# A change to a kernel

A Trainium2 kernel in raw Bass. Each change is traced through the code before it is run; then its result is given, and at the end why.

## The inputs

The reference program's inputs, by name, type and shape:

~~~text
x: float32 [3125, 32]
src: int32 [100000]
dst: int32 [100000]
edge_attr_16: float32 [100000, 16]
L0_gnn_kernel: float32 [16, 1024]
L0_gnn_bias: float32 [1024]
L1_gnn_W1: float32 [48, 48]
L1_gnn_b1: float32 [48]
L1_gnn_W2: float32 [32, 48]
L1_gnn_b2: float32 [32]
~~~

## The kernel

This version passes the check below. Parts that the changes do not touch are left out, as marked.

~~~python
from contextlib import ExitStack
import concourse.bass as bass
import numpy as np
from concourse import mybir
F32 = mybir.dt.float32
F32R = mybir.dt.float32r
BF16 = mybir.dt.bfloat16
I16 = mybir.dt.int16
U8 = mybir.dt.uint8
I32 = mybir.dt.int32
ALU = mybir.AluOpType
ACT = mybir.ActivationFunctionType
AX = mybir.AxisListType
EDGE_TILE = 125
GROUP_TILES = 4
GROUP = EDGE_TILE * GROUP_TILES
SUPER_GROUPS = 2
SUPER = GROUP * SUPER_GROUPS
NODE_TILE = 128
BANK = 512
SPLIT = 2
PARTS = 3
HALVES = 2
QUARTERS = 4
WINDOW_NODES = NODE_TILE // SPLIT
SPAN = BANK - WINDOW_NODES
PIECE = EDGE_TILE
PIECES = SUPER // PIECE
CLOSE_CHUNKS = 2
CLOSE_ROWS = CLOSE_CHUNKS * 128
BONDS_AT = (48, 64, 0, 96)
EARLY_SUPERS = 8
BOND_SEGMENTS = 8
# ... lines 34 to 38 left out
    return isinstance(s, int) and s == 0
def times(s, slot):
    return s // 2 + 1 if isinstance(s, int) else (s - slot) // 2 + 1
def paired_loop(engine, count, body):
    body(0, 0)
    body(1, 1)
# ... lines 45 to 52 stand in the diff
    HID = w1_node.shape[1]
    TILES = E // EDGE_TILE
    GROUPS = E // GROUP
    SUPERS = E // SUPER
    NODE_TILES = -(-N // NODE_TILE)
    FULL = N // NODE_TILE
    TAIL = N - FULL * NODE_TILE
    NODES = NODE_TILES * NODE_TILE
    HALF_TILES = -(-NODE_TILES // HALVES)
    HALF_NODES = HALF_TILES * NODE_TILE
    QUARTER_NODES = NODES // QUARTERS
    TABLE_TILES = HALVES * HALF_TILES
    CHUNKS = BOND * D // 128
    ROW = BOND + 1
    CLOSE_NODES = CLOSE_ROWS // ROW
    COLS = PARTS * D + 1
    ACC_BANKS = -(-(NODES - WINDOW_NODES) // SPAN)
    ROWS_DST, ROWS_SRC = range(2)
    top = ExitStack()
    def sb(ctx, name, shape, dt):
        return ctx.enter_context(nc.sbuf_tensor(name, shape, dt))
    def pb(ctx, name, shape, dt=F32):
        return ctx.enter_context(nc.psum_tensor(name, shape, dt))
    def sem(name):
        return top.enter_context(nc.semaphore(name))
    row_table = nc.dram_tensor("row_table", (2, E), I16, kind="Internal").ap()
    near_table = nc.dram_tensor("near_table", (1, E), U8, kind="Internal").ap()
    half_table = nc.dram_tensor("half_table", (2, HALVES, E), BF16, kind="Internal").ap()
    edge_table = nc.dram_tensor("edge_table", (NODES * ROW, D), F32, kind="Internal").ap()
    bond_parts_dram = nc.dram_tensor("bond_parts_dram", (SPLIT * BOND, E), F32, kind="Internal").ap()
    hidden_table = nc.dram_tensor("hidden_table", (NODES, HID), F32, kind="Internal").ap()
    low_dram = nc.dram_tensor("low_dram", (1, GROUPS), F32, kind="Internal").ap()
    first_dram = nc.dram_tensor("first_dram", (1, GROUPS), I32, kind="Internal").ap()
    piece_first_dram = nc.dram_tensor("piece_first_dram", (1, E // PIECE), I32, kind="Internal").ap()
    spread_dram = nc.dram_tensor("spread_dram", (1, GROUPS), F32, kind="Internal").ap()
    piece_spread_dram = nc.dram_tensor("piece_spread_dram", (1, E // PIECE), F32, kind="Internal").ap()
# ... lines 89 to 95 stand in the diff
    dst_near_col = sb(top, "dst_near_col", [EDGE_TILE, TILES], F32)
    first = sb(top, "first", [1, GROUPS], I32)
# ... lines 98 to 118 stand in the diff
        for half in range(HALVES):
            high, low, whole = pair_views(half)
            step(vec.tensor_copy(high, whole))
            step(vec.tensor_tensor(low, whole, high, ALU.subtract))
    with ExitStack() as ctx:
        PREP = GROUPS // 2
        PER = GROUPS // PREP
# ... lines 126 to 128 left out
        pick_16 = sb(ctx, "pick_16", [PREP, 2, PER * GROUP], I16)
        near_8 = sb(ctx, "near_8", [PREP, PER * GROUP], U8)
        halves = sb(ctx, "halves", [PREP, 2, HALVES, PER * GROUP], BF16)
# ... lines 132 to 144 left out
        col_i = sb(ctx, "col_i", [EDGE_TILE, 2, TILES], I32)
        col_f = sb(ctx, "col_f", [EDGE_TILE, TILES], F32)
        quarter = sb(ctx, "quarter", [EDGE_TILE, TILES], F32)
        above = sb(ctx, "above", [EDGE_TILE, TILES], F32)
        low_wide = sb(ctx, "low_wide", [EDGE_TILE, GROUPS], F32)
        spread_row = sb(ctx, "spread_row", [1, GROUPS], F32)
# ... lines 151 to 172 stand in the diff
        nodes_loaded = sem("nodes_loaded")
        consts_loaded = sem("consts_loaded")
        tiles_known = sem("tiles_known")
# ... lines 176 to 182 stand in the diff
        edge_stored = sem("edge_stored")
        consts_high = sem("consts_high")
        prep_stored = sem("prep_stored")
        rows_stored = sem("rows_stored")
        near_loaded = sem("near_loaded")
        prep_step = sem("prep_step")
        early_loaded = sem("early_loaded")
        early_split = sem("early_split")
        early_stored = sem("early_stored")
# ... lines 192 to 220 stand in the diff
                sp.wait_ge(prep_stored, 80)
# ... lines 222 to 269 stand in the diff
                    act.wait_ge(edge_made, h + 1)
                    nc.scalar.activation(edge_rows[:, h, :].rearrange("p (a r) -> p a r", a=2), edge_ps[:, h % EDGE_PS, :, 0:ROW * D // 2],
                                         ACT.Copy).then_inc(edge_copied, 1)
                    if (h + 1) % STORE_TILES == 0:
                        tiles = slice(h + 1 - STORE_TILES, h + 1)
                        act.wait_ge(edge_copied, h + 1)
                        act.dma_start(edge_table.rearrange("(h p r) d -> p h (r d)", p=NODE_TILE, r=ROW)[:, tiles, :], edge_rows[:, tiles, :]).then_inc(edge_stored, 16)
# ... lines 277 to 285 stand in the diff
            def _(dve):
                done = [0]
                def step(instruction):
                    done[0] += 1
                    instruction.then_inc(prep_step, 1)
                    dve.wait_ge(prep_step, done[0])
# ... lines 292 to 296 left out
                step(v.tensor_tensor(piece_spread[:, :], piece_high[:, :], piece_low[:, :], ALU.subtract))
                step(v.tensor_scalar(piece_first_i[:, :], piece_low[:, :], float(ROW), None, ALU.mult))
# ... lines 299 to 302 left out
                step(v.tensor_tensor(spread[:, :], high[:, :], low[:, :], ALU.subtract))
                step(v.scalar_tensor_tensor(out=column[:, :], in0=bank[:, :], scalar=float(WINDOW_NODES), in1=low[:, :], op0=ALU.mult, op1=ALU.add))
# ... lines 305 to 308 left out
                step(v.scalar_tensor_tensor(out=pick_16[:, :, :], in0=half_f[:, :, :], scalar=-float(HALF_NODES), in1=rows_f[:, :, :],
                                            op0=ALU.mult, op1=ALU.add))
                for p in range(PREP_PIECES):
                    at = slice(p * PIECE, (p + 1) * PIECE)
                    step(v.tensor_scalar(near_8[:, at], rows_f[:, 0, at], piece_low[:, p:p + 1], None, ALU.subtract))
                v.sem_inc(rows_ready, 1)
# ... lines 315 to 324 left out
                dve.wait_ge(near_loaded, 80)
                step(v.tensor_tensor(dst_near_col[:, :].rearrange("p (g t) -> p g t", g=GROUPS),
                                     dst_col[:, :].rearrange("p (g t) -> p g t", g=GROUPS),
                                     low_wide[:, :].unsqueeze(2).to_broadcast([EDGE_TILE, GROUPS, GROUP_TILES]), ALU.subtract))
                step(v.tensor_reduce(widest[:, :], spread_row[:, :], AX.X, ALU.max))
                step(v.tensor_scalar(is_near[:, :], widest[:, :], float(WINDOW_NODES - 1), None, ALU.is_le))
# ... lines 331 to 337 stand in the diff
                        step(v.tensor_copy(w1_edge_parts[rows, 0:HID], w_edge_high[rows, :]))
                    else:
                        step(v.tensor_tensor(w1_edge_parts[rows, 0:HID], w_edge_f[rows, :], w_edge_high[rows, :], ALU.subtract))
    messages = sb(top, "messages", [EDGE_TILE, TILES, D], F32)
    def far_parts(ctx, name, index, bond, bond_whole, turned, turned_ps, send_ps, spread_ps, index_loaded, bond_loaded, bond_stored, bond_cleared,
                  bond_high, bond_split, slot_free, turned_done, turned_copied, send_done, send_copied, store_bonds, load_bonds, store_last_bonds, bond_low):
        POOL_PICKS = (0,)
        VECTOR_PICKS = [h for h in range(HALF_TILES) if h not in POOL_PICKS]
# ... lines 346 to 350 left out
        outer = sb(ctx, name("outer"), [128, 2, CHUNKS, GROUP], F32)
        raw = sb(ctx, name("raw"), [128, SUPER], F32)
        gather_ps = spread_ps[:, 0:SUPER_GROUPS, :]
        bond_ps = spread_ps[:, SUPER_GROUPS:SUPER_GROUPS + CHUNKS, :]
# ... lines 355 to 373 left out
        def pick_before(s, h):
            slot = pick_slot(h)
            earlier = [g for g in range(h) if pick_slot(g) == slot]
            if earlier:
                return s * HALF_TILES + earlier[-1] + 1
            return s * HALF_TILES - HALF_TILES + max(g for g in range(HALF_TILES) if pick_slot(g) == slot) + 1
        def sync_part(sp):
            def body(s, slot):
# ... lines 382 to 387 left out
                sp.dma_start(index[:, slot, :], row_table[ROWS_DST:ROWS_DST + 1, bass.ds(start, SUPER)].partition_broadcast(128)).then_inc(index_loaded[slot], 16)
# ... lines 389 to 396 left out
                for half in range(HALVES):
                    sp.dma_start(mask[half * 64:half * 64 + 64, slot, :],
                                 half_table[0, half:half + 1, bass.ds(start, SUPER)].partition_broadcast(64)).then_inc(mask_loaded[slot], 16)
            paired_loop(sp, SUPERS, body)
            store_last_bonds(sp)
        def vector_part(dve):
            def picks(s, slot):
                dve.wait_ge(index_loaded[slot], times(s, slot) * 16)
                for h in VECTOR_PICKS:
                    wait(dve, pick_used, pick_before(s, h))
                    nc.vector.tensor_scalar(pick[:, pick_slot(h), :], index[:, slot, :], node_id[:, h:h + 1], None, ALU.is_equal).then_inc(pick_ready, 1)
# ... lines 408 to 418 left out
            def groups(s, slot):
# ... lines 420 to 422 left out
            def step(instruction):
                made[0] += 1
                instruction.then_inc(pairs_made, 1)
                dve.wait_ge(pairs_made, made[0])
# ... lines 427 to 429 left out
        def scalar_part(act):
# ... lines 431 to 443 left out
            def bond_parts(s, slot):
                act.wait_ge(bond_loaded[slot], times(s, slot) * 16 * SPLIT)
                wait(act, bond_spread, s * (2 * SUPER_GROUPS) - 2 * SUPER_GROUPS)
                wait(act, bond_stored[slot], times(s, slot) * 16 - 16)
                nc.scalar.activation(bond[:, slot, :], bond_whole[:, slot, :], ACT.Copy).then_inc(bond_high, 1)
# ... lines 449 to 472 left out
        def tensor_part(pe):
            H = HALF_TILES
            def gather(s, slot):
                if first_use(s):
                    pe.wait_ge(pairs_made, 2 * HALVES)
# ... lines 478 to 492 left out
            def turn_bias(s):
                wait(pe, turned_copied, s)
                pe.wait_ge(x_copied, s * 2 + 2)
                turn(bias_sb[:, :], x_sb[:, :, :], True, False).then_inc(bias_done, 1)
            def turn_outer(s, j):
                pe.wait_ge(outer_done, s * 4 + j + 3)
                turn(kernel_sb[:, 2 * j, :], outer[:, :, 2 * j, :], False, False)
                turn(kernel_sb[:, 2 * j + 1, :], outer[:, :, 2 * j + 1, :], False, j == 1).then_inc(turned_done, 1)
# ... lines 501 to 531 left out
        def pool_part(pool):
            def first_pick(s, slot):
# ... lines 534 to 536 left out
                nc.gpsimd.tensor_scalar(pick[:, pick_slot(0), :], index[:, slot, :], node_id[:, 0:1], None, ALU.is_equal).then_inc(first_ready, 1)
            def clear_half(s, slot):
                pool.wait_ge(mask_loaded[slot], times(s, slot) * 16 * HALVES)
# ... lines 540 to 558 left out
    def message_stage():
        ctx = ExitStack()
# ... lines 561 to 578 left out
        def store_bonds(sp, s, slot, start):
# ... lines 580 to 582 left out
            sp.dma_start(bond_parts_dram[:, bass.ds(start, SUPER)], bond[at:at + SPLIT * BOND, slot, :].bitcast(F32)).then_inc(bond_stored[slot], 16)
        def load_bonds(sp, slot, start):
            for at in BONDS_AT[:SPLIT]:
                sp.dma_start(bond_whole[at:at + BOND, slot, :], bond_rows[:, bass.ds(start, SUPER)]).then_inc(bond_loaded[slot], 16)
# ... lines 587 to 591 left out
        def bond_low(slot):
            low = bond[64:128, slot, :]
            nc.gpsimd.tensor_tensor(low, bond_whole[64:128, slot, :], low, ALU.subtract).then_inc(bond_split, 1)
        far_ctx = ExitStack()
        index = sb(far_ctx, name("index"), [128, 2, SUPER], I16)
        bond = sb(far_ctx, name("bond"), [128, 2, SUPER], F32R)
# ... lines 598 to 643 left out
        def sync_close(sp):
            def edges(s, pair):
# ... lines 646 to 651 left out
                if not early(s, TABLE_SLOTS):
                    sp.wait_ge(product_done, s * CLOSE_CHUNKS - (TABLE_SLOTS - 2) * CLOSE_CHUNKS)
                    sp.sem_inc(slot_free, 1)
                sp.dma_start(bonds[0:SPLIT * BOND, pair, :, :].rearrange("b s e -> b (s e)").bitcast(F32), bond_parts_dram[:, bass.ds(start, 2 * SUPER)]).then_inc(bond_loaded[pair], 16)
                sp.dma_start(near[:, pair * 2:pair * 2 + 2, :], near_table[0:1, bass.ds(start, 2 * SUPER)].partition_broadcast(128)
                             ).then_inc(index_loaded[pair], 16)
            def body(s, slot):
                if slot % 2 == 0:
                    edges(s, slot // 2)
                if not early(s, TABLE_SLOTS):
                    sp.wait_ge(turned_done, s * CLOSE_CHUNKS - (TABLE_SLOTS - 1) * CLOSE_CHUNKS)
# ... lines 663 to 665 left out
        def vector_close(dve):
            def body(s, slot):
                dve.wait_ge(index_loaded[slot // 2], rounds(s, slot) * 16)
                for c in range(CLOSE_CHUNKS):
                    dve.wait_ge(spread_done, s * CLOSE_CHUNKS + c + 1)
# ... lines 671 to 679 left out
        def scalar_close(act):
            def copy_turned(s, slot):
                act.wait_ge(turned_done, s * CLOSE_CHUNKS + CLOSE_CHUNKS)
# ... lines 683 to 709 left out
        def tensor_close(pe):
# ... lines 711 to 715 left out
            def turn(s, slot, c):
                to = turn_bank(slot)[:, 0:SUPER_GROUPS * EDGE_TILE]
# ... lines 718 to 729 left out
            def body(s, slot):
                pe.wait_ge(bond_loaded[slot // 2], rounds(s, slot) * 16)
                for c in range(CLOSE_CHUNKS):
                    if not early(s, 1):
                        pe.wait_ge(product_done, s * CLOSE_CHUNKS - CLOSE_CHUNKS + c + 1)
# ... lines 735 to 747 left out
            for c in range(CLOSE_CHUNKS):
                pe.wait_ge(product_done, (SUPERS - 1) * CLOSE_CHUNKS + c + 1)
                turn(SUPERS - 1, last_slot, c)
            send(SUPERS - 1, 1)
        def pool_close(pool):
            nc.gpsimd.memset(bonds[:, :, :, :].bitcast(F32), 0.0).then_inc(ones_set, 1)
            pool.wait_ge(ones_set, 1)
            nc.gpsimd.memset(bonds[SPLIT * BOND:SPLIT * BOND + 1, :, :, :].bitcast(F32), 1.0).then_inc(ones_set, 1)
            by_segment = lambda a: a.rearrange("b (s c) -> s b c", s=BOND_SEGMENTS)
            def load(i):
                start = EARLY_SUPERS * SUPER + i * CHUNK
                pool.dma_start(chunk_whole[:, :], by_segment(bond_rows[:, bass.ds(start, CHUNK)])).then_inc(chunk_loaded, 16)
            def split(i):
                start = EARLY_SUPERS * SUPER + i * CHUNK
                pool.wait_ge(high_done, i + 1)
                nc.gpsimd.tensor_tensor(chunk_low[:, :], chunk_whole[:, :], chunk_high[:, :], ALU.subtract).then_inc(low_done, 1)
                pool.wait_ge(low_done, i + 1)
                pool.sem_inc(chunk_ready, 1)
                for part, of in ((bond_parts_dram[0:BOND, :], chunk_high), (bond_parts_dram[BOND:, :], chunk_low)):
                    pool.dma_start(by_segment(part[:, bass.ds(start, CHUNK)]), of[:, :].bitcast(F32)).then_inc(chunk_stored, 16)
# ... lines 768 to 813 left out
    def source_stage():
        ctx = ExitStack()
        BATCH = 8
# ... lines 817 to 847 left out
        with inner, nc.Block() as block:
            @block.scalar
            def _(act):
# ... lines 851 to 858 left out
                def end(s, n):
# ... lines 860 to 874 left out
            def _(dve):
                def low(s, slot):
                    dve.wait_ge(high_done, s + 1)
                    nc.vector.tensor_tensor(parts[:, slot % 2, :, D:2 * D], messages[:, bass.ds(s * BATCH, BATCH), :], parts[:, slot % 2, :, 0:D],
                                            ALU.subtract).then_inc(low_done, 1)
                def mask(s, slot):
                    shape = [EDGE_TILE, BATCH, QUARTERS, SPLIT * D]
                    dve.wait_ge(low_done, s + 1)
                    wait(dve, place_used, s * BATCH - (SLOTS - 1) * BATCH)
                    nc.vector.tensor_tensor(masked[:, slot % SLOTS, :, :, :], parts[:, slot % 2, :, :].unsqueeze(2).to_broadcast(shape),
                                            quarter_mask[:, bass.ds(s * BATCH, BATCH), :].unsqueeze(3).to_broadcast(shape), ALU.mult).then_inc(masked_done, 1)
# ... lines 886 to 948 left out
        TURN_TILES = 128 // D
# ... lines 950 to 964 left out
        with ctx, nc.Block() as block:
# ... lines 966 to 982 left out
            def _(sp):
                sp.wait_ge(blocks_cleared, 1)
                for i in range(TURN_TILES):
                    sp.dma_start(w1_blocks[i * D:(i + 1) * D, i, :], w1_node).then_inc(w1_loaded, 16)
# ... lines 987 to 992 left out
            def _(pe):
# ... lines 994 to 1002 left out
                for b in range(2):
                    for g in range(b * BANK_TURNS, min((b + 1) * BANK_TURNS, TURNS)):
                        of = node_feats[:, turn_start(g):turn_start(g) + TURN_TILES, :].rearrange("p h d -> p (h d)")
# ... lines 1006 to 1018 left out
            def _(dve):
                v = nc.vector
                done = [0]
                def step(instruction):
                    done[0] += 1
                    instruction.then_inc(node_step, 1)
                    dve.wait_ge(node_step, done[0])
                v.tensor_copy(by_half(sums[:, 1, :]), sums_ps[:, 1, :, 0:HALF_QUARTER]).then_inc(sums_copied, 1)
                for b in range(2):
                    dve.wait_ge(nodes_summed, b + 1)
                    at = slice(b * BANK_TILES, min((b + 1) * BANK_TILES, NODE_TILES))
                    of = node_ps[:, b, 0:(at.stop - at.start) * D].rearrange("p (h d) -> p h d", d=D)
# ... lines 1031 to 1034 left out
    def hidden_stage():
        ctx = ExitStack()
# ... lines 1037 to 1046 left out
        bond = sb(ctx, name("bond"), [128, 2, 2, SUPER], F32R)
# ... lines 1048 to 1095 left out
        with ctx, nc.Block() as block:
            @block.sync
            def _(sp):
                def body(s, slot):
# ... lines 1100 to 1105 left out
                    sp.dma_start(index[:, slot, :], row_table[ROWS_SRC:ROWS_SRC + 1, bass.ds(start, SUPER)].partition_broadcast(128)).then_inc(index_loaded[slot], 16)
# ... lines 1107 to 1110 left out
                    for at, of in BOND_COPIES:
                        sp.dma_start(bond[at:at + of.shape[0], LOOKED_UP, slot, :].bitcast(F32), of[:, bass.ds(second, SUPER)]).then_inc(bond_loaded[LOOKED_UP][slot], 16)
                    wait(sp, gather_ready, s - 1)
                    sp.sem_inc(slot_free, 1)
                    for half in range(HALVES):
                        sp.dma_start(mask[half * 64:half * 64 + 64, slot, :],
                                     half_table[1, half:half + 1, bass.ds(start, SUPER)].partition_broadcast(64)).then_inc(mask_loaded[slot], 16)
                    wait(sp, hidden_done, (in_turn(PICKED, s - 2) + 1) * SUPER_GROUPS)
                    sp.sem_inc(slot_free, 1)
                    for at, of in BOND_COPIES:
                        sp.dma_start(bond[at:at + of.shape[0], PICKED, slot, :].bitcast(F32), of[:, bass.ds(start, SUPER)]).then_inc(bond_loaded[PICKED][slot], 16)
                sp.dma_start(src_id[:, :], src_cols[:, FIRST_LOOKED_UP:TILES]).then_inc(src_loaded, 16)
                looped(sp, body)
            @block.gpsimd
            def _(pool):
                nc.gpsimd.memset(bond[:, :, :, :].bitcast(F32), 0.0).then_inc(bond_cleared, 1)
# ... lines 1127 to 1136 left out
            def _(dve):
                def clear_half(s, slot):
                    dve.wait_ge(pick_used, s * HALF_TILES + HALF_TILES)
                    dve.wait_ge(mask_loaded[slot], times(s, slot) * 16 * HALVES)
# ... lines 1141 to 1144 left out
                def body(s, slot):
                    dve.wait_ge(index_loaded[slot], times(s, slot) * 16)
                    for n, h in enumerate(VECTOR_PICKS):
# ... lines 1148 to 1150 left out
                        nc.vector.tensor_scalar(pick[:, pick_slot(h), :], index[:, slot, :], node_id[:, h:h + 1], None, ALU.is_equal).then_inc(pick_ready, 1)
# ... lines 1152 to 1154 left out
            def _(act):
                def distance(s, slot, n):
# ... lines 1157 to 1159 left out
                    nc.scalar.activation(pick[:, pick_slot(h), :], index[:, slot, :], ACT.Abs, bias=node_id[:, h:h + 1], scale=-1.0).then_inc(distance_ready, 1)
                def end(s, n):
# ... lines 1162 to 1164 left out
                def relu(kind, s, k):
                    act.wait_ge(hidden_done, in_turn(kind, s) * SUPER_GROUPS + k + 1)
                    wait(act, turned_done, in_turn(kind, s))
                    nc.scalar.activation(hidden[0:HID, k, :], hidden_ps[0:HID, k, 0:GROUP], ACT.Relu, bias=b1_sb[:, 0:1]).then_inc(relu_done, 1)
# ... lines 1169 to 1266 left out
    def target_stage():
        ctx = ExitStack()
        name = lambda n: f"dst_{n}"
        RING = 5
        BATCH = 40
# ... lines 1272 to 1293 left out
        def vector_part(dve, near):
            def low_parts(s, slot):
                dve.wait_ge(middle_done, s + 1)
                nc.vector.tensor_tensor(parts[:, slot, :, 2 * D:3 * D], rest[:, slot, :, :], parts[:, slot, :, D:2 * D],
                                        ALU.subtract).then_inc(parts_ready, 1)
            def rest_parts(s, slot):
                dve.wait_ge(high_done, s + 1)
                nc.vector.tensor_tensor(rest[:, slot, :, :], messages[:, bass.ds(s * BATCH, BATCH), :], parts[:, slot, :, 0:D],
                                        ALU.subtract).then_inc(rest_done, 1)
# ... lines 1303 to 1310 left out
            def body_far(s, slot):
                rest_parts(s, slot)
                low_parts(s, slot)
                for t in range(BATCH):
                    q = s * BATCH + t
                    wait(dve, parts_free, q + 1 - RING)
                    nc.vector.tensor_scalar(place[:, t % RING, :], node_iota[:, :], dst_col[:, bass.ds(q, 1)], None, ALU.is_equal).then_inc(place_ready, 1)
# ... lines 1318 to 1352 left out
        with inner, nc.Block() as block:
            @block.gpsimd
            def _(pool):
                nc.gpsimd.memset(parts[:, :, :, COLS - 1:COLS], 1.0).then_inc(ones_set, 1)
# ... lines 1357 to 1390 left out
        with ctx, nc.Block() as block:
            @block.scalar
            def _(act):
                for b in range(0, ACC_BANKS, 2):
                    n = SPAN if b < ACC_BANKS - 1 else NODES - b * SPAN
                    nc.scalar.activation(sums[:, b * SPAN:b * SPAN + n], sums_ps[:, b * BANK:b * BANK + n], ACT.Copy).then_inc(sums_copied, 1)
# ... lines 1397 to 1399 left out
            def _(pe):
                pe.wait_ge(node_step, 1)
                for half in range(2):
                    to, n = node_sums(half)
                    if half:
                        pe.wait_ge(node_step, 2)
                    for h in range(n):
                        tile = half * HALF + h
                        last = nc.tensor.matmul(to[:, h, :], sums[:, tile * NODE_TILE:(tile + 1) * NODE_TILE], sum_parts_sb[:, :], start=True, stop=True)
                    last.then_inc(nodes_summed, 1)
            @block.vector
            def _(dve):
                v = nc.vector
                done = [0]
                def step(instruction):
                    done[0] += 1
                    instruction.then_inc(node_step, 1)
                    dve.wait_ge(node_step, done[0])
                for b in range(1, ACC_BANKS, 2):
                    n = SPAN if b < ACC_BANKS - 1 else NODES - b * SPAN
                    v.tensor_copy(sums[:, b * SPAN:b * SPAN + n], sums_ps[:, b * BANK:b * BANK + n]).then_inc(sums_copied, 1)
                dve.wait_ge(sums_copied, ACC_BANKS)
                start = sums[:, SPAN:ACC_BANKS * SPAN].rearrange("c (b n) -> c b n", n=SPAN)[:, :, 0:WINDOW_NODES]
                step(v.tensor_tensor(start, start, sums_ps[:, 0:(ACC_BANKS - 1) * BANK].rearrange("c (b n) -> c b n", n=BANK)[:, :, SPAN:BANK], ALU.add))
                wide = lambda a: a.unsqueeze(2).to_broadcast([128, NODE_TILES, D])
                for half in range(2):
                    of, n = node_sums(half)
                    at = slice(half * HALF, half * HALF + n)
                    dve.wait_ge(nodes_summed, half + 1)
                    v.tensor_scalar(count[:, at], of[:, :, D], 1.0, None, ALU.max)
                    step(v.tensor_copy(value[:, at, :], of[:, :, 0:D]))
                step(v.reciprocal(count[:, :], count[:, :]))
                step(v.tensor_tensor(value[:, :, :], value[:, :, :], wide(count[:, :]), ALU.mult))
                step(v.tensor_tensor(value[:, :, :], value[:, :, :], b2_sb[:, :].unsqueeze(1).to_broadcast([128, NODE_TILES, D]), ALU.add))
                step(v.tensor_scalar(value[:, :, :], value[:, :, :], 0.0, None, ALU.max))
                step(v.tensor_tensor(value[:, :, :], value[:, :, :], node_feats[:, 0:NODE_TILES, :], ALU.add))
                normalize(dve, step, 1, value, square, stat, root, variance_done, root_done)
                v.sem_inc(sums_done, 1)
            @block.sync
            def _(sp):
                sp.wait_ge(sums_done, 1)
                sp.dma_start(out[0:FULL * NODE_TILE, :].rearrange("(h p) d -> p h d", p=NODE_TILE), node_feats[:, 0:FULL, :]).then_inc(stored, 16)
                sp.dma_start(out[FULL * NODE_TILE:N, :], node_feats[0:TAIL, FULL, :]).then_inc(stored, 16)
# ... lines 1443 to 1447 left out
    top.close()
def laid_out(x, src, dst, edge_attr_16, L0_gnn_kernel, L0_gnn_bias, L1_gnn_W1, L1_gnn_b1, L1_gnn_W2, L1_gnn_b2):
    a = {k: np.asarray(v) for k, v in locals().items()}
    x, src, dst, bond = a["x"], a["src"], a["dst"], a["edge_attr_16"]
    D, E, BOND = x.shape[1], src.shape[0], bond.shape[1]
    nodes = -(-x.shape[0] // NODE_TILE) * NODE_TILE
    row = np.arange(BOND * D) // D
    spread_bond = (np.arange(BOND)[:, None] == row[None, :]).reshape(BOND, -1, 128)
    spread_x = np.arange(128)[:, None] % D == np.arange(128)[None, :] % D
    kernel, bias = a["L0_gnn_kernel"].reshape(BOND, D, D), a["L0_gnn_bias"].reshape(D, D)
    node_kernel = np.concatenate([kernel.transpose(2, 0, 1), bias.T[:, None, :]], axis=1)
    close_row = np.arange(128)[:, None] * CLOSE_CHUNKS + np.arange(CLOSE_CHUNKS)[None, :]
    spread_close = np.arange(BOND + 1)[:, None, None] == close_row.T[None, :, :] % (BOND + 1)
    column = np.arange(128)
    sum_quarters = (column // (SPLIT * D) * D + column % D)[:, None] == np.arange(2 * D)[None, :]
# ... lines 1463 to 1482 stand in the diff
    from concourse.bass_utils import run_bass_kernel_spmd
    arrays = laid_out(**inputs)
    nc = bacc.Bacc("TRN2", target_bir_lowering=False, num_devices=1)
    args = {n: nc.dram_tensor(n, v.shape, mybir.dt.from_np(v.dtype), kind="ExternalInput").ap() for n, v in arrays.items()}
    out = nc.dram_tensor("out", arrays["x"].shape, F32, kind="ExternalOutput").ap()
    gnn_program(nc, **args, out=out)
    r = run_bass_kernel_spmd(nc, [arrays], core_ids=[0])
    return r.results[0]["out"]
~~~

## The check

Each version is built for the chip and then run in the instruction-level simulator with its race detector on. The run must end, and the outputs must be finite and agree with the reference within bounds. A version can fail by a data race, a semaphore race, a deadlock, NaN or inf, wrong values, a read of memory that it has not written, or a refusal by the build. The simulator fills memory that was never written with NaN and refuses most reads of bytes that still belong to an earlier tile.

## Change 1, to the kernel above

~~~diff
--- before.py
+++ after.py
@@ -45,8 +45,8 @@
     with engine.Fori(1, count // 2) as r:
         body(r * 2, 0)
         body(r * 2 + 1, 1)
-def gnn_program(nc, x, src_rows, dst_rows, src_cols, dst_cols, bond_rows, edge_kernel, edge_bias, w1_node, w1_edge,
-                b1, w2, b2, x_cols, node_kernel, node_row, node_col, close_col, span_starts, spread_bond, spread_close, spread_x, sum_quarters, sum_parts, identity, out):
+def gnn_program(nc, x, src_rows, dst_rows, src_cols, dst_cols, bond_rows, w1_node, consts, shapes,
+                node_row, x_tiles, node_kernel, span_starts, out):
     N, D = x.shape
     E = src_rows.shape[0]
     BOND = bond_rows.shape[0]
@@ -89,7 +89,6 @@
     node_feats = sb(top, "node_feats", [128, TABLE_TILES, D], F32)
     pair_parts = sb(top, "pair_parts", [128, HALF_TILES, HALVES, SPLIT, D], F32R)
     node_iota = sb(top, "node_iota", [EDGE_TILE, NODES], I16)
-    node_id = sb(top, "node_id", [128, HALF_TILES], F32)
     src_quarter_col = sb(top, "src_quarter_col", [EDGE_TILE, TILES], F32)
     src_quarter = sb(top, "src_quarter", [EDGE_TILE, TILES], BF16)
     dst_col = sb(top, "dst_col", [EDGE_TILE, TILES], F32)
@@ -98,21 +97,21 @@
     piece_first = sb(top, "piece_first", [1, E // PIECE], I32)
     is_close = sb(top, "is_close", [1, 1], I32)
     is_near = sb(top, "is_near", [1, 1], I32)
-    kernel_sb = sb(top, "kernel_sb", [128, CHUNKS, D], F32)
-    bias_sb = sb(top, "bias_sb", [128, D], F32)
     w1_node_parts = sb(top, "w1_node_parts", [128, SPLIT, 128], F32R)
     w1_edge_parts = sb(top, "w1_edge_parts", [128, 128], F32R)
-    close_node = sb(top, "close_node", [128, CLOSE_CHUNKS], F32)
     spread_close_sb = sb(top, "spread_close_sb", [128, CLOSE_CHUNKS, 128], F32R)
-    b1_sb = sb(top, "b1_sb", [HID, 1], F32)
-    w2_sb = sb(top, "w2_sb", [128, D], F32)
-    b2_sb = sb(top, "b2_sb", [128, D], F32)
     spread_bond_sb = sb(top, "spread_bond_sb", [128, CHUNKS, 128], F32R)
     spread_x_sb = sb(top, "spread_x_sb", [128, 128], F32R)
-    sum_quarters_sb = sb(top, "sum_quarters_sb", [128, 2 * D], F32)
-    sum_parts_sb = sb(top, "sum_parts_sb", [COLS, D + 1], F32)
-    identity_sb = sb(top, "identity_sb", [128, 128], F32)
     zeros = sb(top, "zeros", [128, BANK], BF16)
+    consts_sb = sb(top, "consts_sb", [128, consts.shape[1]], F32)
+    def columns(of, sizes):
+        ends = [sum(sizes[:i + 1]) for i in range(len(sizes))]
+        return [of[:, end - n:end] for end, n in zip(ends, sizes)]
+    kernel_cols, bias_sb, w2_sb, b2_sb, sum_quarters_sb, sum_parts_cols, identity_sb, close_node, node_id, b1_cols = columns(
+        consts_sb, [CHUNKS * D, D, D, D, 2 * D, D + 1, 128, CLOSE_CHUNKS, HALF_TILES, 1])
+    kernel_sb = kernel_cols.rearrange("p (c d) -> p c d", c=CHUNKS)
+    sum_parts_sb = sum_parts_cols[0:COLS, :]
+    b1_sb = b1_cols[0:HID, :]
     def pair_views(half):
         return pair_parts[:, :, half, 0, :], pair_parts[:, :, half, 1, :], node_feats[:, half * HALF_TILES:(half + 1) * HALF_TILES, :]
     def make_pairs(step, vec):
@@ -151,22 +150,21 @@
         widest = sb(ctx, "widest", [1, 1], F32)
         piece_spread_row = sb(ctx, "piece_spread_row", [1, E // PIECE], F32)
         piece_widest = sb(ctx, "piece_widest", [1, 1], F32)
-        x_cols_sb = sb(ctx, "x_cols_sb", [128, NODES], F32)
+        EDGE_PS = 4
+        x_tiles_sb = sb(ctx, "x_tiles_sb", [128, -(-NODE_TILES // EDGE_PS), NODE_TILE], F32)
         node_kernel_sb = sb(ctx, "node_kernel_sb", [128, ROW * D], F32)
         edge_rows = sb(ctx, "edge_rows", [128, NODE_TILES, ROW * D], F32)
-        spread_close_f = sb(ctx, "spread_close_f", [128, CLOSE_CHUNKS, 128], F32)
-        EDGE_PS = 4
         edge_ps = pb(ctx, "edge_ps", [128, EDGE_PS, 2, BANK])
         STORE_TILES = 5
         EARLY = EARLY_SUPERS * SUPER
         early_whole = sb(ctx, "early_whole", [128, EARLY // BOND_SEGMENTS], F32)
         early_high = sb(ctx, "early_high", [128, EARLY // BOND_SEGMENTS], F32R)
         early_low = sb(ctx, "early_low", [128, EARLY // BOND_SEGMENTS], F32R)
-        w_node_f = sb(ctx, "w_node_f", [128, 2, HID], F32)
-        w_edge_f = sb(ctx, "w_edge_f", [128, HID], F32)
+        shapes_sb = sb(ctx, "shapes_sb", [128, shapes.shape[1]], F32)
+        spread_bond_cols, spread_x_f, spread_close_cols, w_node_f, w_edge_f = columns(shapes_sb, [CHUNKS * 128, 128, CLOSE_CHUNKS * 128, HID, HID])
+        spread_bond_f = spread_bond_cols.rearrange("p (c n) -> p c n", c=CHUNKS)
+        spread_close_f = spread_close_cols.rearrange("p (c n) -> p c n", c=CLOSE_CHUNKS)
         w_edge_high = sb(ctx, "w_edge_high", [128, HID], F32R)
-        spread_bond_f = sb(ctx, "spread_bond_f", [128, CHUNKS, 128], F32)
-        spread_x_f = sb(ctx, "spread_x_f", [128, 128], F32)
         cleared = sem("cleared")
         rows_loaded = sem("rows_loaded")
         cols_loaded = sem("cols_loaded")
@@ -176,7 +174,6 @@
         rows_ready = sem("rows_ready")
         halves_known = sem("halves_known")
         halves_ready = sem("halves_ready")
-        cols_cleared = sem("cols_cleared")
         kernel_loaded = sem("kernel_loaded")
         edge_made = sem("edge_made")
         edge_copied = sem("edge_copied")
@@ -192,29 +189,16 @@
         by_segment = lambda a: a.rearrange("b (s c) -> s b c", s=BOND_SEGMENTS)
         by_prep = lambda row: row.rearrange("(q c) -> q c", q=PREP)
         by_piece = lambda a: a.rearrange("q (p e) -> q p e", p=PREP_PIECES)
-        consts = [(close_node[:, :], close_col), (node_iota[:, :], node_row.partition_broadcast(EDGE_TILE)), (node_id[:, :], node_col),
-                  (kernel_sb[:, :, :], edge_kernel), (bias_sb[0:D, :], edge_bias), (b1_sb[:, :], b1),
-                  (w2_sb[0:HID, :], w2), (b2_sb[:, :], b2.partition_broadcast(128)),
-                  (spread_x_f[:, :], spread_x),
-                  (sum_quarters_sb[:, :], sum_quarters), (sum_parts_sb[:, :], sum_parts), (identity_sb[:, :], identity)]
-        consts += [(w_node_f[i * D:(i + 1) * D, 0, :], w1_node) for i in range(128 // D)]
-        consts += [(w_edge_f[at:at + BOND, :], w1_edge) for at in BONDS_AT]
-        consts += [(spread_close_f[at:at + BOND, :, :], spread_close[0:BOND]) for at in range(0, SPLIT * BOND, BOND)]
-        consts += [(spread_close_f[SPLIT * BOND:SPLIT * BOND + 1, :, :], spread_close[BOND:ROW])]
-        consts += [(spread_bond_f[at:at + BOND, :, :], spread_bond) for at in BONDS_AT[:SPLIT]]
         with nc.Block() as block:
             @block.sync
             def _(sp):
                 sp.dma_start(rows_i[:, 0, :], by_prep(dst_rows)).then_inc(rows_loaded, 16)
-                sp.wait_ge(cols_cleared, 1)
-                for g in range(EDGE_PS):
-                    sp.dma_start(x_cols_sb[g * D:(g + 1) * D, 0:N], x_cols).then_inc(kernel_loaded, 16)
-                    sp.dma_start(node_kernel_sb[g * D:(g + 1) * D, :], node_kernel).then_inc(kernel_loaded, 16)
-                sp.dma_start(early_whole[:, :], by_segment(bond_rows[:, 0:EARLY])).then_inc(early_loaded, 16)
                 sp.dma_start(rows_i[:, 1, :], by_prep(src_rows)).then_inc(rows_loaded, 16)
                 sp.dma_start(starts[:, :], span_starts.partition_broadcast(PREP)).then_inc(rows_loaded, 16)
                 sp.dma_start(col_i[:, 0, :], src_cols).then_inc(cols_loaded, 16)
                 sp.dma_start(col_i[:, 1, :], dst_cols).then_inc(cols_loaded, 16)
+                sp.dma_start(shapes_sb[:, :], shapes).then_inc(consts_loaded, 16)
+                sp.dma_start(consts_sb[:, :], consts).then_inc(consts_loaded, 16)
                 sp.wait_ge(tiles_known, 1)
                 for to, of in ((low_dram, low), (first_dram, first_i), (spread_dram, spread), (piece_first_dram, piece_first_i), (piece_spread_dram, piece_spread)):
                     sp.dma_start(to.rearrange("o (q c) -> (o q) c", q=PREP), of[:, :]).then_inc(prep_stored, 16)
@@ -222,48 +206,48 @@
                 sp.dma_start(low_wide[:, :], low_dram.partition_broadcast(EDGE_TILE)).then_inc(near_loaded, 16)
                 for to, of in ((first, first_dram), (spread_row, spread_dram), (piece_first, piece_first_dram), (piece_spread_row, piece_spread_dram)):
                     sp.dma_start(to[:, :], of).then_inc(near_loaded, 16)
+                sp.wait_ge(rows_ready, 1)
+                sp.dma_start(by_prep(near_table[0, :]), near_8[:, :]).then_inc(rows_stored, 16)
+                sp.dma_start(by_prep(row_table[ROWS_DST, :]), pick_16[:, 0, :]).then_inc(rows_stored, 16)
+                sp.dma_start(by_prep(row_table[ROWS_SRC, :]), pick_16[:, 1, :]).then_inc(rows_stored, 16)
+                sp.wait_ge(early_split, 2)
+                sp.dma_start(by_segment(bond_parts_dram[0:BOND, 0:EARLY]), early_high[:, :].bitcast(F32)).then_inc(early_stored, 16)
+                sp.dma_start(by_segment(bond_parts_dram[BOND:, 0:EARLY]), early_low[:, :].bitcast(F32)).then_inc(early_stored, 16)
+                sp.dma_start(node_iota[:, :], node_row.partition_broadcast(EDGE_TILE)).then_inc(nodes_loaded, 16)
                 sp.wait_ge(cleared, 1)
                 sp.dma_start(node_feats[:, 0:FULL, :], x[0:FULL * NODE_TILE, :].rearrange("(h p) d -> p h d", p=NODE_TILE)).then_inc(nodes_loaded, 16)
                 sp.dma_start(node_feats[0:TAIL, FULL, :], x[FULL * NODE_TILE:N, :]).then_inc(nodes_loaded, 16)
-                for to, of in consts:
-                    sp.dma_start(to, of).then_inc(consts_loaded, 16)
-                sp.wait_ge(early_split, 2)
-                sp.dma_start(by_segment(bond_parts_dram[0:BOND, 0:EARLY]), early_high[:, :].bitcast(F32)).then_inc(early_stored, 16)
-                sp.dma_start(by_segment(bond_parts_dram[BOND:, 0:EARLY]), early_low[:, :].bitcast(F32)).then_inc(early_stored, 16)
-                sp.wait_ge(rows_ready, 1)
-                sp.dma_start(by_prep(row_table[ROWS_DST, :]), pick_16[:, 0, :]).then_inc(rows_stored, 16)
-                sp.dma_start(by_prep(near_table[0, :]), near_8[:, :]).then_inc(rows_stored, 16)
-                sp.dma_start(by_prep(row_table[ROWS_SRC, :]), pick_16[:, 1, :]).then_inc(rows_stored, 16)
                 sp.wait_ge(halves_ready, 2)
                 for side in range(2):
                     for half in range(HALVES):
                         sp.dma_start(by_prep(half_table[side, half, :]), halves[:, side, half, :]).then_inc(rows_stored, 16)
                 sp.wait_ge(early_stored, 32)
                 sp.wait_ge(rows_stored, 16 * (3 + 2 * HALVES))
-                sp.wait_ge(nodes_loaded, 32)
+                sp.wait_ge(nodes_loaded, 48)
             @block.gpsimd
             def _(pool):
-                nc.gpsimd.memset(x_cols_sb[:, :], 0.0).then_inc(cols_cleared, 1)
-                for t in (node_feats[:, FULL:TABLE_TILES, :], bias_sb[:, :], w2_sb[:, :], spread_bond_f[:, :, :], spread_close_f[:, :, :], w_edge_f[:, :],
-                          w1_node_parts[:, :, :].bitcast(F32), w1_edge_parts[:, :].bitcast(F32), zeros[:, :]):
+                for t in (node_feats[:, FULL:TABLE_TILES, :], w1_node_parts[:, :, :].bitcast(F32), w1_edge_parts[:, :].bitcast(F32), zeros[:, :]):
                     last = nc.gpsimd.memset(t, 0.0)
                 last.then_inc(cleared, 1)
                 pool.wait_ge(early_split, 1)
                 nc.gpsimd.tensor_tensor(early_low[:, :], early_whole[:, :], early_high[:, :], ALU.subtract).then_inc(early_split, 1)
             @block.tensor
             def _(pe):
-                pe.wait_ge(kernel_loaded, 32 * EDGE_PS)
+                pe.wait_ge(kernel_loaded, 32)
                 for h in range(NODE_TILES):
                     rows = slice(h % EDGE_PS * D, (h % EDGE_PS + 1) * D)
                     if h >= EDGE_PS:
                         pe.wait_ge(edge_copied, h - EDGE_PS + 1)
                     for part in range(2):
                         here = slice(part * ROW * D // 2, (part + 1) * ROW * D // 2)
-                        last = nc.tensor.matmul(edge_ps[:, h % EDGE_PS, part, 0:ROW * D // 2], x_cols_sb[rows, h * NODE_TILE:(h + 1) * NODE_TILE],
+                        last = nc.tensor.matmul(edge_ps[:, h % EDGE_PS, part, 0:ROW * D // 2], x_tiles_sb[rows, h // EDGE_PS, :],
                                                 node_kernel_sb[rows, here], start=True, stop=True)
                     last.then_inc(edge_made, 1)
             @block.scalar
             def _(act):
+                act.dma_start(node_kernel_sb[:, :], node_kernel).then_inc(kernel_loaded, 16)
+                act.dma_start(x_tiles_sb[:, :, :], x_tiles).then_inc(kernel_loaded, 16)
+                act.dma_start(early_whole[:, :], by_segment(bond_rows[:, 0:EARLY])).then_inc(early_loaded, 16)
                 act.wait_ge(early_loaded, 16)
                 nc.scalar.activation(early_high[:, :], early_whole[:, :], ACT.Copy).then_inc(early_split, 1)
                 for h in range(NODE_TILES):
@@ -277,9 +261,9 @@
                 act.wait_ge(halves_known, 1)
                 nc.scalar.activation(halves[:, :, 1, :], half_f[:, :, :], ACT.Copy).then_inc(halves_ready, 1)
                 nc.scalar.activation(halves[:, :, 0, :], half_f[:, :, :], ACT.Relu, bias=1.0, scale=-1.0).then_inc(halves_ready, 1)
-                act.wait_ge(consts_loaded, 16 * len(consts))
+                act.wait_ge(consts_loaded, 32)
                 for to, of in ((spread_close_sb[:, :, :], spread_close_f[:, :, :]), (spread_bond_sb[:, :, :], spread_bond_f[:, :, :]), (spread_x_sb[:, :], spread_x_f[:, :]),
-                               (w1_node_parts[:, 0, 0:HID], w_node_f[:, 0, :]), (w_edge_high[:, :], w_edge_f[:, :])):
+                               (w1_node_parts[:, 0, 0:HID], w_node_f[:, :]), (w_edge_high[:, :], w_edge_f[:, :])):
                     nc.scalar.activation(to, of, ACT.Copy).then_inc(consts_high, 1)
                 act.wait_ge(edge_stored, 16 * (NODE_TILES // STORE_TILES))
             @block.vector
@@ -331,7 +315,7 @@
                 step(v.tensor_reduce(piece_widest[:, :], piece_spread_row[:, :], AX.X, ALU.max))
                 step(v.tensor_scalar(is_close[:, :], piece_widest[:, :], float(CLOSE_NODES - 1), None, ALU.is_le))
                 dve.wait_ge(consts_high, 5)
-                step(v.tensor_tensor(w1_node_parts[:, 1, 0:HID], w_node_f[:, 0, :], w1_node_parts[:, 0, 0:HID], ALU.subtract))
+                step(v.tensor_tensor(w1_node_parts[:, 1, 0:HID], w_node_f[:, :], w1_node_parts[:, 0, 0:HID], ALU.subtract))
                 for i, at in enumerate(BONDS_AT):
                     rows = slice(at // 32 * 32, at // 32 * 32 + 32)
                     if i < SPLIT:
@@ -1463,20 +1447,31 @@
     sum_parts = np.zeros((PARTS * D + 1, D + 1), np.float32)
     sum_parts[np.arange(PARTS * D), np.arange(PARTS * D) % D] = 1
     sum_parts[PARTS * D, D] = 1
+    groups = 128 // D
+    x_tiles = np.zeros((-(-nodes // (groups * NODE_TILE)) * groups * NODE_TILE, D), np.float32)
+    x_tiles[:x.shape[0]] = x
+    x_tiles = x_tiles.reshape(-1, groups, NODE_TILE, D).transpose(1, 3, 0, 2).reshape(groups * D, -1, NODE_TILE)
+    def full(block, at=0):
+        rows = np.zeros((128, block.reshape(block.shape[0], -1).shape[1]), np.float32)
+        rows[at:at + block.shape[0]] = block.reshape(block.shape[0], -1)
+        return rows
+    spread_close = spread_close.astype(np.float32)
+    spread_bond = spread_bond.astype(np.float32)
+    w1_edge = a["L1_gnn_W1"].T[D:]
+    node_col = np.arange(-(-nodes // (HALVES * NODE_TILE)) * NODE_TILE, dtype=np.float32).reshape(-1, NODE_TILE).T
+    consts = [a["L0_gnn_kernel"].reshape(BOND, D, D).transpose(0, 2, 1).reshape(-1, 128, D).transpose(1, 0, 2),
+              a["L0_gnn_bias"].reshape(D, D).T, a["L1_gnn_W2"].T, np.tile(a["L1_gnn_b2"][None, :], (128, 1)), sum_quarters, sum_parts, np.eye(128),
+              close_row // (BOND + 1), node_col, a["L1_gnn_b1"][:, None]]
+    consts = np.concatenate([full(block) for block in consts], axis=1)
+    shapes = [sum(full(spread_bond, at) for at in BONDS_AT[:SPLIT]), full(spread_x), sum(full(spread_close[:BOND], at) for at in range(0, SPLIT * BOND, BOND)) + full(spread_close[BOND:], SPLIT * BOND),
+              np.tile(a["L1_gnn_W1"].T[:D], (groups, 1)), sum(full(w1_edge, at) for at in BONDS_AT)]
+    shapes = np.concatenate(shapes, axis=1)
     laid = dict(
         x=x, src_rows=src, dst_rows=dst, src_cols=src.reshape(-1, EDGE_TILE).T, dst_cols=dst.reshape(-1, EDGE_TILE).T,
-        bond_rows=bond.T,
-        edge_kernel=a["L0_gnn_kernel"].reshape(BOND, D, D).transpose(0, 2, 1).reshape(-1, 128, D).transpose(1, 0, 2),
-        edge_bias=a["L0_gnn_bias"].reshape(D, D).T,
-        w1_node=a["L1_gnn_W1"].T[:D], w1_edge=a["L1_gnn_W1"].T[D:], b1=a["L1_gnn_b1"][:, None],
-        w2=a["L1_gnn_W2"].T, b2=a["L1_gnn_b2"][None, :],
+        bond_rows=bond.T, w1_node=a["L1_gnn_W1"].T[:D], consts=consts.astype(np.float32), shapes=shapes.astype(np.float32),
         node_row=np.arange(nodes, dtype=np.int16)[None, :],
-        node_col=np.arange(-(-nodes // (HALVES * NODE_TILE)) * NODE_TILE, dtype=np.float32).reshape(-1, NODE_TILE).T,
-        x_cols=x.T, node_kernel=node_kernel.reshape(D, -1),
-        close_col=(close_row // (BOND + 1)).astype(np.float32), spread_close=spread_close.astype(np.float32),
-        span_starts=np.arange(SPAN, nodes - WINDOW_NODES, SPAN, dtype=np.float32)[None, :],
-        spread_bond=spread_bond.astype(np.float32), spread_x=spread_x.astype(np.float32),
-        sum_quarters=sum_quarters.astype(np.float32), sum_parts=sum_parts, identity=np.eye(128, dtype=np.float32))
+        x_tiles=x_tiles, node_kernel=np.tile(node_kernel.reshape(D, -1), (groups, 1)),
+        span_starts=np.arange(SPAN, nodes - WINDOW_NODES, SPAN, dtype=np.float32)[None, :])
     return {k: np.ascontiguousarray(v) for k, v in laid.items()}
 def kernel(**inputs):
     import concourse.bacc as bacc
~~~

### Trace

1. The hunks, in order.
- Signature: many small inputs become `consts`, `shapes` and `x_tiles`; `w1_node` stays.
- Top tensors: `kernel_sb`, `bias_sb`, `w2_sb`, `b2_sb`, `sum_quarters_sb`, `sum_parts_sb`, `identity_sb`, `close_node`, `node_id` and `b1_sb` become column views of `consts_sb`.
- Prep tensors: `x_cols_sb` becomes `x_tiles_sb`; `spread_*_f`, `w_node_f` and `w_edge_f` become views of `shapes_sb`.
- Semaphores: `cols_cleared` goes away; `kernel_loaded` counts 32, `consts_loaded` 32 and `nodes_loaded` 48.
- Sync queue: constants are loaded early, `node_iota` moves onto `nodes_loaded`, and the stores change order.
- Pool: one memset goes, and the list feeding `cleared` shrinks.
- PE indexes `x_tiles_sb`. Act issues three loads and changes its constants wait. DVE drops an index of `w_node_f`.
- Host: the arrays are packed.

2. Column order of `consts`. The views have sizes CHUNKS*D, D, D, D, 2D, D+1, 128, 2, HALF_TILES, 1. The row layout in `BONDS_AT` and the four-group packing fit D=32 and BOND=16: 128, 32, 32, 32, 64, 33, 128, 2, HALF_TILES, 1. The host list is kernel (128 x 4 x 32), bias, W2.T, tiled b2, sum_quarters, sum_parts, eye, close, node_col, b1. Widths and order match. `full` pads to 128 rows with zeros, so the rows of `bias_sb` and `w2_sb` once zeroed by Pool arrive as zeros from DRAM.

3. `shapes`: sizes 512, 128, 256, HID, HID. `spread_bond` is placed at rows 48 and 64. `spread_close` takes rows 0 and 16 plus the last row at 32, which equals the removed DMA list. `w1_edge` goes to 48, 64, 0 and 96. `np.tile(W1.T[:D], (4, 1))` replaces four DMAs. No NaN row remains, since each view has 128 written rows.

4. `x_tiles`: reshape(-1, 4, 128, 32), transpose(1, 3, 0, 2), giving row g*32+d, block T, column n. For h=0 PE reads rows 0:32, block 0; h=5 reads rows 32:64, block 1, which is node tile 5; the last h follows the same formula, with ceil(NODE_TILES/4) blocks. The kernel rows are tiled four times. Operands start at partitions 0, 32, 64 and 96, legal row tiles in the Trainium skill's page on TensorE. The values hold.

5. `kernel_loaded`: two DMAs of 16 each, waited at 32, the full total. The Trainium skill's DMA page says only the full count means that all data landed; 32 can be met only by both. `consts_loaded` likewise: two DMAs, wait 32. `early_loaded`: one DMA, wait 16. These close.

6. `nodes_loaded` now carries three DMAs. Could a DVE wait of 32 in the prep block be met by `node_iota`? The printed wait is on Sync, at 48. `make_pairs` makes four steps for two halves, and `far_parts` has its own `step` on `pairs_made` with PE waiting `2 * HALVES`, so the pairs appear to be built after this block. Some DVE prep lines are left out; nothing printed shows a consumer at 32.

7. Could Sync's new order deadlock? It waits `tiles_known`, `prep_stored` 80 (five stores), then issues the near loads, then waits `rows_ready`, whose row inputs are already issued. `early_split` 2 needs Act's copy and Pool's subtract, with Act's load on its own queue. `cleared` comes from Pool before Pool waits on `early_split`. `halves_ready` needs Act past its edge loop, fed by PE, and `halves_known` from DVE. No cycle appears. `rows_stored` totals 16 * 7 as its wait demands.

8. Which ordering did the removed Sync block carry? Before, Sync ran `sp.wait_ge(cleared, 1)` and only then issued the loop of `consts` DMAs. So Act's `consts_loaded` wait implied that Pool's memsets were done. Afterwards `shapes_sb` and `consts_sb` are issued near the head of the queue, before `sp.wait_ge(cleared, 1)`. `consts_loaded` at 32 therefore says nothing about `cleared`.

9. Does anything written under that wait still get memset by Pool? Pool's list keeps `w1_node_parts[:, :, :].bitcast(F32)` and `w1_edge_parts[:, :].bitcast(F32)`. Act, after `act.wait_ge(consts_loaded, 32)`, writes `w1_node_parts[:, 0, 0:HID]` with an activation Copy. Both write the same bytes: 128 partitions, part 0, columns 0 to HID-1.

10. Does another edge order Pool before Act? Act's waits in program order are `early_loaded` 16 (its own DMA), `edge_made` h+1 (PE, which waits `kernel_loaded` and `edge_copied`), `edge_copied` (itself), `halves_known` (DVE), and `consts_loaded`. PE lost its dependence on Pool with `cols_cleared`, and even that increment preceded the other memsets. DVE's printed waits are `prep_step`, `near_loaded` 80 and `consts_high` 5. `near_loaded` DMAs precede Sync's `cleared` wait. The path to `halves_known` runs through left-out DVE lines, but DVE did not need `cleared` before the halves in the old scheme, and none is printed.

11. The same hole on DVE: `w1_node_parts[:, 1, 0:HID]` and the `w1_edge_parts` rows are written after `consts_high` 5, which comes from Act's five copies. That chain also lacks `cleared`. Pool's `cleared` reaches only Sync, whose later work (node feature loads, half tables) Act and DVE do not await before these writes. Pool's `early_split` increment to 2 is likewise awaited only by Sync in the printed lines.

12. The memset of `node_feats[:, FULL:TABLE_TILES, :]` against the x load of `node_feats[0:TAIL, FULL, :]` remains ordered, since those DMAs still follow Sync's `cleared` wait. `zeros` is written only by Pool here. Space barely moves: the packed tensors hold the same columns and `w_node_f` loses one part.

13. Weighing. The packing, counts and queue order hold on the printed lines. The fault met first is the Pool memset of `w1_node_parts` against Act's copy into it, then DVE's writes into `w1_node_parts` and `w1_edge_parts`: write after write across engines with no semaphore path. In time the memsets probably finish first, so values would likely be right, but the race detector should report the missing order on every schedule. The residual doubt is a `cleared` wait in an unseen DVE line ahead of `halves_known`. The forecast is a data race.

Verdict before the run: it fails with a data race (chance of passing: 8 in 100).

### Result

The version failed with a data race.

~~~text
RaceCondition: Single-core race (core 0)
WRITE(w1_node_parts) without proper synchronization with prior op WRITE(w1_node_parts) which is Pool instruction #6, but this WRITE is only synchronized with Pool instructions through #4.
Prior Instruction I-93 :  PL Memset out=[dt.float32@w1_node_parts_set:[[256, 128], [1, 256]]] mode=Const constant=0 
Current Instruction I-246 : ACT Activation out=[dt.float32r@w1_node_parts_set:[[256, 128], [1, 48]]] in=[dt.float32@shapes_sb_set+896:[[992, 128], [1, 48]], 0, 1, 0] func=ActivationFunctionType.Copy  update:S[consts_high]++1
~~~

## Trying a fix

Steps 9 to 11 found it: Pool's `w1_node_parts` memset is I-93, Pool instruction #6, and Act's 48-column Copy from `shapes_sb` is I-246, synchronized only through #4. Act needs `cleared`; a wait there also covers both tensors' DVE writes through `consts_high`.

~~~diff
--- before.py
+++ after.py
@@ -263,4 +263,5 @@
                 nc.scalar.activation(halves[:, :, 0, :], half_f[:, :, :], ACT.Relu, bias=1.0, scale=-1.0).then_inc(halves_ready, 1)
                 act.wait_ge(consts_loaded, 32)
+                act.wait_ge(cleared, 1)
                 for to, of in ((spread_close_sb[:, :, :], spread_close_f[:, :, :]), (spread_bond_sb[:, :, :], spread_bond_f[:, :, :]), (spread_x_sb[:, :], spread_x_f[:, :]),
                                (w1_node_parts[:, 0, 0:HID], w_node_f[:, :]), (w_edge_high[:, :], w_edge_f[:, :])):
~~~

`cleared` is raised by Pool's last memset, so Act's copies and, through `consts_high` at 5, DVE's writes into both tensors now follow all of them. Pool waits on nothing before that increment, and no count changes, so no deadlock or semaphore race should arise. The remaining risk is a second fault in the packed constants or in left-out readers, which this early race may have hidden; the traced widths and row placements speak against it. Chance of passing: 90 in 100.

The patched version passed the check.

The run confirms that one wait on `cleared` removes the reported race and that the check finds no other fault in the patched version; the patched version was not run on a chip. The patch cures the fault and keeps the early packed loads. It orders more than the fault needs: the copies into `spread_close_sb`, `spread_bond_sb` and `spread_x_sb`, which Pool does not clear, wait too. The same wait before the copy into `w1_node_parts` would leave them free.

## Why change 1 failed

The deciding rule, that engines are ordered only by semaphores, comes from the Trainium skill's architecture page, which calls unsynchronised access a real hazard. Before the change, Sync's wait on `cleared` ahead of the loop `for to, of in consts` protected Act's copies through `consts_loaded`. A memset that landed after Act's copy would zero the high part of those weights; the failing version was not run on a chip.

The trace in hindsight. The forecast before change 1 was right. Steps 8 and 9 decided it. Step 12 is false in "Space barely moves": `x_cols_sb` had 128 x NODE_TILES columns, and `x_tiles_sb` has 128 x ceil(NODE_TILES / 4), about a quarter. Step 10 rested partly on left-out DVE lines before `halves_known`; the message settles that they bring Act no edge from the memset. Step 6 guessed where the pairs are built; the patched version's pass raises no objection there. Step 11's second fault, on DVE, is likely but not named by the message. The patched version does not have it, since `consts_high` at 5 now follows `cleared`. Its pass also supports steps 2 to 5 on packing and counts, and step 7 on deadlock.

To carry over. When loads are moved ahead of a wait on their queue, list every engine that relied on their completion semaphore to imply that wait, and check each access that the wait covered, here Pool's memsets, against the later reads and writes of the same bytes.
